# A change to a kernel

A Trainium2 kernel in raw Bass. Each change is traced through the code before it is run; then its result is given, and at the end why.

## The inputs

From the reference program:

~~~python
kernel_name = 'mk_vit_tower_d1_tok_img512_r4_bef040'
~~~

The reference program's inputs, by name, type and shape:

~~~text
x: float32 [128, 3, 224, 224]
L0_tok_W: float32 [128, 2352]
L0_tok_b: float32 [128]
L0_tok_class_token: float32 [1, 128]
L0_tok_pos_embed: float32 [65, 128]
L0_attn_W_ih: float32 [512, 128]
L0_attn_W_hh: float32 [512, 128]
L0_attn_b_ih: float32 [512]
L0_attn_b_hh: float32 [512]
L0_ffn_router_w: float32 [16, 128]
L0_ffn_router_b: float32 [16]
L0_ffn_w1: float32 [16, 512, 128]
L0_ffn_b1: float32 [16, 512]
L0_ffn_w2: float32 [16, 128, 512]
L0_ffn_b2: float32 [16, 128]
~~~

## The kernel

This version passes the check below. Parts that the changes do not touch are left out, as marked.

~~~python
from contextlib import ExitStack
import numpy as np
import concourse.bass as bass
from concourse import mybir
P = 128
B, C, IMG, GRID, HID = 128, 3, 224, 8, 128
PATCH = IMG // GRID
IN_D = C * PATCH * PATCH
T = GRID * GRID + 1
KC = IN_D // P
KREST = IN_D - KC * P
KBIAS = 64
KS = 11
E, FF = 16, 512
FC = FF // P
TOKENS = T * B
HALVES = 2
ROWS = HALVES * P
CAP = TOKENS + ROWS
TILES_B = (2 * TOKENS - E) // ROWS + E
ROW = HID + 2
EPS = 1e-5
W_SCALE = 1024.0
G_SCALE = 256.0
E_SCALE = 256.0
PIECE = 256
PIECES = E * 2 * FF // PIECE
UG = 8
SIZES = [8] * 5 + [4] * 5 + [3, 2]
NX = 4
NPOS = 4
NY = 8
NP = 18
PACK = 4
NO_ROW = float(1 << 20)
CT = 5
NO = 8
C_ID, C_TRI, C_ONE, C_IOTA, C_EBASE, C_TOK, C_BSC, C_POW, C_J = np.cumsum([0, P, P, P, UG * E, E, T, 4, 1]).tolist()
C_END = C_J + 1
def constants():
# ... lines 41 to 44 left out
    c[:, C_IOTA:C_EBASE] = np.tile(np.arange(E) - E, UG)
# ... lines 46 to 51 left out
def tower(nc, x, w, w_rest, cls, pos, w_ih, w_hh, b_ih, b_hh, rw, rb, we, b1, b2, const, out):
    F32, F16, I32 = mybir.dt.float32, mybir.dt.float16, mybir.dt.int32
    ALU, ACT, AX = mybir.AluOpType, mybir.ActivationFunctionType, mybir.AxisListType
    ctx = ExitStack()
    with ctx:
        def sb(name, shape, dt=F32):
            return ctx.enter_context(nc.sbuf_tensor(name, shape, dt))
        def sem(name):
            return ctx.enter_context(nc.semaphore(name))
        sent = nc.dram_tensor("sent", [E * CAP + ROWS, ROW], F32, kind="Internal").ap()
        back = nc.dram_tensor("back", [2 * TOKENS, HID], F32, kind="Internal").ap()
        cst = sb("cst", [P, C_END])
        ident16 = sb("ident16", [P, P], F16)
        tri16 = sb("tri16", [P, P], F16)
        ones16 = sb("ones16", [P, P], F16)
        patches = sb("patches", [P, NX, KC + 1, P])
# ... lines 68 to 75 left out
        rws = sb("rws", [HID, E])
        rbs = sb("rbs", [P, UG, E])
        ex_hi = sb("ex_hi", [P, E, 2, FF], F16)
        ex_lo = sb("ex_lo", [P, E, 2, FF], F16)
        ex_raw = sb("ex_raw", [P, 4, PIECE])
# ... lines 81 to 90 left out
        shift2 = sb("shift2", [P, 2])
# ... lines 92 to 95 left out
        wih_lo = sb("wih_lo", [HID, 4, HID], F16)
        whh_hi = sb("whh_hi", [HID, 4, HID], F16)
        whh_lo = sb("whh_lo", [HID, 4, HID], F16)
        gate = sb("gate", [HID, 4, B])
        c2 = sb("c2", [HID, B])
        ca = sb("ca", [HID, B])
        cb = sb("cb", [HID, B])
        tc = sb("tc", [HID, B])
        h2 = sb("h2", [HID, 2, B])
        h2_hi = sb("h2_hi", [HID, 2, B], F16)
        h2_lo = sb("h2_lo", [HID, 2, B], F16)
        h1 = sb("h1", [P, T, HID])
        yn = sb("yn", [P, NY, HID])
        ynT = sb("ynT", [HID, 2, B])
        pay = sb("pay", [P, NP, ROW])
        lg = sb("lg", [P, T, E])
# ... lines 112 to 123 left out
        count = sb("count", [P, E])
# ... lines 125 to 134 left out
        def part(words):
            used[0] += words
            return arena[:, used[0] - words:used[0]]
        xt = [part(HALVES * ROW).rearrange("p (a w) -> p a w", a=HALVES) for _ in range(4)]
# ... lines 139 to 141 left out
        xTs = [part(ROWS).bitcast(F16) for _ in range(2)]
# ... lines 143 to 146 left out
        bank = [ctx.enter_context(nc.psum_tensor(f"bank{i}", [P, 512], F32)) for i in range(8)]
        ps_tok = bank[0:2]
        ps_gate = bank[2:4]
        ps_T, ps_h, ps_logit, ps_rank = bank[4:8]
        ps_down = bank[0:2]
        ps_in = [b[:, 0:ROWS].bitcast(F16) for b in bank[6:8]]
        def ps_up(n, half):
            return bank[2 + 2 * (n % 2) + half]
        first_in = sem("first_in")
# ... lines 156 to 165 left out
        veps_done, rstd_done, shift_done = sem("veps_done"), sem("rstd_done"), sem("shift_done")
        xT_ps, xT_hi_done, xT_lo_done = sem("xT_ps"), sem("xT_hi_done"), sem("xT_lo_done")
        gates_ps, gates_done = sem("gates_ps"), sem("gates_done")
        ca_done, cb_done, c_done = sem("ca_done"), sem("cb_done"), sem("c_done")
        tc_done, h_hi_done, h_done, h_lo_done = sem("tc_done"), sem("h_hi_done"), sem("h_done"), sem("h_lo_done")
        h_ps, h1_done = sem("h_ps"), sem("h1_done")
        yn_done = sem("yn_done")
        pay_hi, pay_lo = sem("pay_hi"), sem("pay_lo")
        yT_ps, yT_done = sem("yT_ps"), sem("yT_done")
        logit_ps = sem("logit_ps")
        r_dve, r_rank = sem("r_dve"), sem("r_rank")
        ids_done = sem("ids_done")
        sent_done = [sem(f"sent_done{i}") for i in range(NP)]
        ex_in = [sem(f"ex_in{i}") for i in range(4)]
        ex_hi_done, ex_lo_done = sem("ex_hi_done"), sem("ex_lo_done")
# ... lines 181 to 183 left out
        pads_sp, pads_act = sem("pads_sp"), sem("pads_act")
        xt_in = [sem(f"xt_in{i}") for i in range(4)]
        b2_in = [sem(f"b2_in{i}") for i in range(4)]
        in_ps, in_done = sem("in_ps"), sem("in_done")
        up_ps, gelu_done, hhi_done, hlo_done = sem("up_ps"), sem("gelu_done"), sem("hhi_done"), sem("hlo_done")
        down_ps, y_done = sem("down_ps"), sem("y_done")
        tagged, dst_done = sem("tagged"), sem("dst_done")
# ... lines 191 to 193 left out
        add_a, add_b = sem("add_a"), sem("add_b")
        out_done = sem("out_done")
        N_FIRST, N_CONST = 6, 3
        R_MASK, R = 13, 17
        GROUPS = len(SIZES)
        STARTS = np.cumsum([0] + SIZES).tolist()
        LAST_SLOT = T - 1 + 6
        def slots_a(eng, step, last=LAST_SLOT):
            for n in range(-5, last + 1):
                step(n)
        def slots_b(eng, step):
            for n in range(-3, TILES_B + 3):
                step(n)
        def place(t):
            g = max(i for i in range(GROUPS) if STARTS[i] <= t)
            return g, t - STARTS[g]
        def group_starting(n):
            for g in range(GROUPS):
                if STARTS[g + 1] - 1 + 3 == n:
                    return g, STARTS[g], SIZES[g]
            return None
        def quick(g):
            return SIZES[g] < UG
        def ready(g):
            return STARTS[g + 1] - 1 + 3 + (1 if quick(g) else 3)
        def send_slots():
            slots, n, room = {}, 0, 0
            for t in range(T):
                first = ready(place(t)[0]) + 1
                if first > n:
                    n, room = first, 1
                if room == 0:
                    n, room = n + 1, (2 if n % 2 else 1) if t >= STARTS[4] else 1
                slots.setdefault(n, []).append(t)
                room -= 1
            return slots
        def through(eng, s, t):
            eng.wait_ge(s, (t + 1))
        def norms(n):
            there = [k for k, t in ((0, n + 2), (1, n - 1)) if 0 <= t <= T - 1]
            return slice(there[0], there[-1] + 1) if there else None
        def normed(n):
            return (n + 3)
        def rows_of(region, row):
            return region[bass.ds(row, ROWS), :].rearrange("(p a) w -> p a w", a=HALVES)
        def rows_sent(eng, t):
            eng.wait_ge(sent_done[t % NP], (t // NP + 1) * 32)
        def patches_in(eng, t):
            eng.wait_ge(x_in[(t - 1) % NX], ((t - 1) // NX + 1) * 32)
# ... lines 243 to 245 left out
            def load_patches(t):
                q = (t - 1) % NX
                row = (t - 1) * IN_D
                sp.dma_start(xraw[q][:, 0:KC, :],
                             x[bass.ds(row, KC * P), :].rearrange("(p c) b -> p c b", c=KC)
                             ).then_inc(x_in[q], 16)
                sp.dma_start(xraw[q][0:KREST, KC, :], x[bass.ds(row + KC * P, KREST), :]
                             ).then_inc(x_in[q], 16)
# ... lines 254 to 259 left out
            def step(n):
                t = n + 6
                if 2 <= t <= T - 1:
                    if t <= NX:
                        sp.wait_ge(ones_in, t)
                    else:
                        sp.wait_ge(tok_done, (t - NX))
                        sp.wait_ge(lo_done, (t - NX))
                    load_patches(t)
                t = n + 4
                if 0 <= t <= T - 1:
                    if t >= NPOS:
                        through(sp, h0_done, t - NPOS)
                    sp.dma_start(posr[:, t % NPOS, :],
                                 pos[bass.ds(t, 1), :].rearrange("a h -> (a h)").partition_broadcast(P)
                                 ).then_inc(pos_in[t % NPOS], 16)
                if n == -3:
                    for dst, src in ((rws[:, :], rw), (rbs[:, :, :], rb.partition_broadcast(P)), (b1s[:, :], b1)):
                        sp.dma_start(dst, src).then_inc(const_in, 16)
                if 0 <= n <= PIECES - 1:
                    if n >= 4:
                        through(sp, ex_lo_done, n - 4)
                    sp.dma_start(ex_raw[:, n % 4, :], we[:, bass.ds(n * PIECE, PIECE)]
                                 ).then_inc(ex_in[n % 4], 16)
# ... lines 284 to 313 left out
            def load(m):
                q = m % NX
                if m >= NX:
                    sp.wait_ge(add_b, (m - NX + 1) * CT)
                sp.dma_start(bk[q], back.rearrange("(b r) h -> b r h", r=2 * T)
                             [:, m * 2 * CT:(m + 1) * 2 * CT, :]).then_inc(bk_in[q], 16)
# ... lines 320 to 328 left out
        def _(act):
# ... lines 330 to 340 left out
            def split(t, a, b):
                q, r = (t - 1) % NX, (t - 1) % 2
                return act.activation(xhi[r][:, a:b, :], xraw[q][:, a:b, :], ACT.Copy)
            def recurrent_weights():
                act.wait_ge(first_in, 16 * N_FIRST)
                act.activation(wih_hi[:, :, :], wih, ACT.Copy, scale=G_SCALE)
                act.activation(whh_hi[:, :, :], whh, ACT.Copy, scale=0.5 * G_SCALE)
                act.activation(ident16[:, :], cst[:, C_ID:C_TRI], ACT.Copy)
                act.activation(tri16[:, :], cst[:, C_TRI:C_ONE], ACT.Copy)
                act.activation(ones16[:, :], cst[:, C_ONE:C_IOTA], ACT.Copy).then_inc(setup_act, 1)
            def step(n):
                if 0 <= n <= T - 1:
                    through(act, gates_ps, n)
                    if n == 0:
                        act.wait_ge(setup_dve, 4)
                    for g in range(4):
                        last = act.activation(gate[:, g, :], ps_gate[n % 2][:, g * B:(g + 1) * B], ACT.Tanh,
                                              bias=lbias[:, 2, g:g + 1],
                                              scale=(1.0 if g == 2 else 0.5) / G_SCALE)
                    last.then_inc(gates_done, 1)
                t = n - 2
                if 0 <= t <= T - 1:
                    through(act, yT_ps, t)
                    if t >= 2:
                        through(act, logit_ps, t - 2)
                    act.activation(ynT[:, t % 2, :], ps_T[:, P:2 * P], ACT.Copy).then_inc(yT_done, 1)
                t = n + 4
                halved = 1 <= t <= T - 1
                if halved:
                    patches_in(act, t)
                    if t > 2:
                        act.wait_ge(tok_done, (t - 2))
                    split(t, 0, KS // 2)
                if 0 <= n <= T - 1:
                    through(act, c_done, n)
                    act.activation(tc[:, :], c2[:, :], ACT.Tanh, scale=0.5).then_inc(tc_done, 1)
                if halved:
                    split(t, KS // 2, KS).then_inc(hi_done, 1)
                if n == -3:
                    recurrent_weights()
                t = n - 1
                if 0 <= t <= T - 1:
                    through(act, shift_done, t)
                    if t >= NY:
                        through(act, pay_lo, t - NY)
                        through(act, yT_ps, t - NY)
                    act.activation(yn[:, t % NY, :], h1[:, t, :], ACT.Identity, bias=shift2[:, t % 2:t % 2 + 1],
                                   scale=rstd[:, 1:2]).then_inc(yn_done, 1)
                t = n + 2
                if 0 <= t <= T - 1:
                    through(act, xT_ps, t)
                    if t >= 2:
                        through(act, gates_ps, t - 2)
                    act.activation(xT_hi[:, t % 2, :], ps_T[:, 0:P], ACT.Copy).then_inc(xT_hi_done, 1)
                t = n - 2
                if 0 <= t <= T - 1:
                    if t >= NP:
                        rows_sent(act, t - NP)
                    through(act, yn_done, t)
                    act.activation(pay[:, t % NP, 0:HID].bitcast(F16)[:, 0:HID], yn[:, t % NY, :],
                                   ACT.Copy).then_inc(pay_hi, 1)
                if 0 <= n <= PIECES - 1:
                    act.wait_ge(ex_in[n % 4], (n // 4 + 1) * 16)
                    flat_hi = ex_hi[:, :, :, :].rearrange("p e m f -> p (e m f)")
                    piece = ex_raw[:, n % 4, :]
                    act.activation(flat_hi[:, bass.ds(n * PIECE, PIECE)], piece, ACT.Copy, scale=E_SCALE)
                    act.activation(piece, piece, ACT.Copy, scale=E_SCALE).then_inc(ex_hi_done, 1)
# ... lines 408 to 415 left out
            def gelu(n, half, e):
                act.wait_ge(up_ps, 2 * n + half + 1)
                up = ps_up(n, half)
                for i in range(2):
                    cols = slice(i * ROWS, (i + 1) * ROWS)
                    last = act.activation(up[:, cols], up[:, cols], ACT.Gelu,
                                          bias=b1s[:, bass.ds(e * FC + 2 * half + i, 1)], scale=1.0 / E_SCALE)
                last.then_inc(gelu_done, 1)
            def round_off(n, half):
                act.wait_ge(gelu_done, 2 * n + half + 1)
                if n >= 4:
                    through(act, down_ps, n - 4)
                act.activation(hhi[n % 4][:, half * 512:(half + 1) * 512], ps_up(n, half)[:, :],
                               ACT.Copy).then_inc(hhi_done, 1)
# ... lines 430 to 443 left out
        def _(dve):
            for q in range(NX):
                dve.memset(xraw[q][KBIAS // 2:KBIAS, KC, :], 0.0)
                dve.memset(xraw[q][KBIAS:KBIAS + 1, KC, :], 1.0).then_inc(ones_in, 1)
            dve.memset(c2[:, :], 0.0)
            dve.memset(h2_hi[:, 1, :], 0.0)
            dve.memset(h2_lo[:, 1, :], 0.0)
            dve.memset(pad[:, :, :], 0.0).then_inc(setup_dve, 1)
# ... lines 452 to 457 left out
            def constants_in():
                dve.wait_ge(first_in, 16 * N_FIRST)
                dve.tensor_copy(count[:, :], cst[:, C_EBASE:C_TOK])
                dve.tensor_copy(tag[:, :, 0], cst[:, C_TOK:C_BSC])
                dve.tensor_tensor(lbias[:, 2, :], lbias[:, 0, :], lbias[:, 1, :], ALU.add).then_inc(setup_dve, 1)
                dve.wait_ge(setup_dve, 3)
                dve.tensor_tensor(lbias[:, 2, :], lbias[:, 2, :], cst[:, C_BSC:C_POW], ALU.mult).then_inc(setup_dve, 1)
                dve.wait_ge(setup_act, 3)
                dve.scalar_tensor_tensor(wih_lo[:, :, :].rearrange("p a b -> p (a b)"),
                                         wih.rearrange("p a b -> p (a b)"), G_SCALE,
                                         wih_hi[:, :, :].rearrange("p a b -> p (a b)"), ALU.mult,
                                         ALU.subtract).then_inc(setup_dve, 1)
                dve.scalar_tensor_tensor(whh_lo[:, :, :].rearrange("p a b -> p (a b)"),
                                         whh.rearrange("p a b -> p (a b)"), 0.5 * G_SCALE,
                                         whh_hi[:, :, :].rearrange("p a b -> p (a b)"), ALU.mult,
                                         ALU.subtract).then_inc(setup_dve, 1)
            def step(n):
                t = n + 1
                if 0 <= t <= T - 1:
                    through(dve, xT_hi_done, t)
                    dve.tensor_tensor(xT_lo[:, t % 2, :], ps_T[:, 0:P], xT_hi[:, t % 2, :],
                                      ALU.subtract).then_inc(xT_lo_done, 1)
                at = group_starting(n)
                if at:
                    route_logits(*at)
                t0, t1 = n + 2, n - 1
                pre, post = 0 <= t0 <= T - 1, 0 <= t1 <= T - 1
                if pre:
# ... lines 486 to 515 left out
                    dve.tensor_scalar(veps[:, both], mv[:, both, 1], EPS, None, ALU.add).then_inc(veps_done, 1)
                if 0 <= n <= T - 1:
                    through(dve, gates_done, n)
                    dve.scalar_tensor_tensor(ca[:, :], gate[:, 1, :], 1.0, c2[:, :], ALU.add,
                                             ALU.mult).then_inc(ca_done, 1)
                    dve.scalar_tensor_tensor(cb[:, :], gate[:, 0, :], 1.0, gate[:, 2, :], ALU.add,
                                             ALU.mult).then_inc(cb_done, 1)
                if both:
                    dve.wait_ge(rstd_done, normed(n))
                if post:
                    dve.scalar_tensor_tensor(shift2[:, t1 % 2:t1 % 2 + 1], mv[:, 1, 0:1], -1.0, rstd[:, 1:2], ALU.mult,
                                             ALU.mult).then_inc(shift_done, 1)
                if 0 <= n <= T - 1:
                    through(dve, cb_done, n)
                    through(dve, ca_done, n)
                    dve.scalar_tensor_tensor(c2[:, :], ca[:, :], 0.5, cb[:, :], ALU.mult, ALU.add).then_inc(c_done, 1)
                if at:
                    route_first(*at)
                    if quick(at[0]):
                        route_second(*at)
                before = group_starting(n - 1)
                if before and not quick(before[0]):
                    route_second(*before)
                if pre:
                    if t0 >= 2:
                        through(dve, xT_ps, t0 - 2)
                    dve.tensor_scalar(xn[:, t0 % 2, :], src0, mv[:, 0, 0:1], rstd[:, 0:1], ALU.subtract,
                                      ALU.mult).then_inc(xn_done, 1)
                if 0 <= n <= T - 1:
                    through(dve, tc_done, n)
                    dve.scalar_tensor_tensor(h2_hi[:, n % 2, :], gate[:, 3, :], 1.0, tc[:, :], ALU.add,
                                             ALU.mult).then_inc(h_hi_done, 1)
                    dve.scalar_tensor_tensor(h2[:, n % 2, :], gate[:, 3, :], 1.0, tc[:, :], ALU.add,
                                             ALU.mult).then_inc(h_done, 1)
                t = n + 4
                if 1 <= t <= T - 1:
                    q, r = (t - 1) % NX, (t - 1) % 2
                    dve.wait_ge(hi_done, t)
                    dve.tensor_tensor(xlo[r][:, :, :], xraw[q][:, 0:KS, :], xhi[r][:, :, :],
                                      ALU.subtract).then_inc(lo_done, 1)
                if 0 <= n <= T - 1:
                    through(dve, h_hi_done, n)
                    through(dve, h_done, n)
                    dve.tensor_tensor(h2_lo[:, n % 2, :], h2[:, n % 2, :], h2_hi[:, n % 2, :],
                                      ALU.subtract).then_inc(h_lo_done, 1)
                if n == -3:
                    constants_in()
                for g in range(GROUPS):
                    if ready(g) == n:
                        route_slots(g, STARTS[g], SIZES[g])
            class Group:
                def __init__(self, g, t0, m, count):
                    self.g, self.m, self.count = g, m, count
                    self.L = lg[:, t0:t0 + m, :]
                    self.D, self.K, self.L2, self.iota = (
                        a[:, 0:m, :] for a in (below, cand, rest, cst[:, C_IOTA:C_EBASE].rearrange(
                            "p (t e) -> p t e", e=E)))
                    self.OH = [oh[:, k, 0:m, :] for k in range(2)]
                    self.most = [top[:, k, t0:t0 + m] for k in range(2)]
                    self.which = (tag[:, t0:t0 + m, 1], second[:, 0:m])
                def by(self, ins):
                    ins.then_inc(r_dve, 1)
                    self.count += 1
                def seen(self):
                    dve.wait_ge(r_dve, self.g * R + self.count)
                def wide(self, row):
                    return row.unsqueeze(2).to_broadcast([P, self.m, E])
                def find(self, k, q):
                    self.by(dve.tensor_reduce(self.most[k], q, AX.X, ALU.max))
                    self.seen()
                    self.by(dve.tensor_tensor(self.D, q, self.wide(self.most[k]), ALU.subtract))
                    self.seen()
                    self.by(dve.scalar_tensor_tensor(lines(self.K), lines(self.D), 0.0, lines(self.iota),
                                                     ALU.is_ge, ALU.mult))
                    self.seen()
                    self.by(dve.tensor_reduce(self.which[k], self.K, AX.X, ALU.min))
                    self.seen()
                    self.by(dve.tensor_tensor(self.OH[k], self.iota, self.wide(self.which[k]), ALU.is_equal))
                    self.seen()
            def lines(a):
                return a.rearrange("p t e -> p (t e)")
            def route_logits(g, t0, m):
                dve.wait_ge(logit_ps, (t0 + m))
                if g == 0:
                    dve.wait_ge(const_in, 16 * N_CONST)
                else:
                    dve.wait_ge(r_dve, g * R)
                dve.tensor_tensor(lg[:, t0:t0 + m, :], ps_logit[:, 0:m * E].rearrange("p (t e) -> p t e", e=E),
                                  rbs[:, 0:m, :], ALU.add).then_inc(r_dve, 1)
            def route_first(g, t0, m):
                r = Group(g, t0, m, 1)
                r.seen()
                r.find(0, r.L)
                r.by(dve.scalar_tensor_tensor(lines(r.L2), lines(r.OH[0]), -1e30, lines(r.L), ALU.mult, ALU.add))
                assert r.count == 7
            def route_second(g, t0, m):
                r = Group(g, t0, m, 7)
                r.seen()
                r.find(1, r.L2)
                r.by(dve.tensor_tensor(mask16[:, 0:m, :], r.OH[0], r.OH[1], ALU.add))
                assert r.count == R_MASK
            def route_slots(g, t0, m):
                r = Group(g, t0, m, R_MASK)
                dve.wait_ge(r_rank, (g + 1))
                r.by(dve.tensor_tensor(rank[:, 0:m, :], ps_rank[:, 0:m * E].rearrange("p (t e) -> p t e", e=E),
                                       count[:, :].unsqueeze(1).to_broadcast([P, m, E]), ALU.add))
                r.seen()
                r.by(dve.tensor_tensor(count[:, :], count[:, :], ps_rank[:, m * E:(m + 1) * E], ALU.add))
                r.by(dve.tensor_tensor(own[:, :, 0:m, :], rank[:, 0:m, :].unsqueeze(1).to_broadcast([P, 2, m, E]),
                                       oh[:, :, 0:m, :], ALU.mult))
                r.seen()
                if g >= 1:
                    dve.wait_ge(ids_done, g)
                r.by(dve.tensor_reduce(slotf[:, :, 0:m], own[:, :, 0:m, :], AX.X, ALU.add))
                assert r.count == R
            slots_a(dve, step)
            done = [0]
            def by(ins):
                ins.then_inc(plan, 1)
                done[0] += 1
            def seen():
                dve.wait_ge(plan, done[0])
# ... lines 638 to 680 left out
            def remainder(n, half):
                dve.wait_ge(hhi_done, 2 * n + half + 1)
                cols = slice(half * 512, (half + 1) * 512)
                dve.tensor_tensor(hlo[n % 4][:, cols], ps_up(n, half)[:, :], hhi[n % 4][:, cols],
                                  ALU.subtract).then_inc(hlo_done, 1)
            def step_b(n):
                j = n + 1
                if 0 <= j <= TILES_B - 1:
                    through(dve, in_ps, j)
                    if j >= 2:
                        dve.wait_ge(up_ps, 2 * (j - 2) + 2)
                    dve.tensor_copy(xTs[j % 2], ps_in[j % 2]).then_inc(in_done, 1)
                j = n - 3
                if 0 <= j <= TILES_B - 1:
                    through(dve, down_ps, j)
# ... lines 696 to 699 left out
                                                 "p (a h) -> p a h", a=HALVES), 1.0 / E_SCALE,
                                             b2r[:, j % 4, :].unsqueeze(1).to_broadcast([P, HALVES, HID]), ALU.mult,
                                             ALU.add).then_inc(y_done, 1)
                j = n - 1
                if 0 <= j <= TILES_B - 1:
                    remainder(j, 0)
                if 0 <= n <= TILES_B - 1:
# ... lines 707 to 715 left out
            def below_most():
                dve.tensor_tensor(lg[:, :, :], lg[:, :, :], top[:, 0, :].unsqueeze(2).to_broadcast([P, T, E]),
                                  ALU.subtract).then_inc(under, 1)
                dve.tensor_tensor(top[:, 1, :], top[:, 1, :], top[:, 0, :], ALU.subtract).then_inc(under, 1)
# ... lines 720 to 738 left out
        def _(pool):
            sends = send_slots()
            def step(n):
                both = norms(n)
                if both:
                    pool.wait_ge(veps_done, normed(n))
                    if n - 1 >= 1:
                        through(pool, yn_done, n - 2)
                    pool.tensor_tensor(rstd[:, both], veps[:, both],
                                       cst[:, C_POW:C_POW + 1].to_broadcast([P, both.stop - both.start]),
                                       ALU.pow).then_inc(rstd_done, 1)
                piece = n - 1
                if 0 <= piece <= PIECES - 1:
                    through(pool, ex_hi_done, piece)
                    flat_hi = ex_hi[:, :, :, :].rearrange("p e m f -> p (e m f)")
                    flat_lo = ex_lo[:, :, :, :].rearrange("p e m f -> p (e m f)")
                    here = bass.ds(piece * PIECE, PIECE)
                    pool.tensor_tensor(flat_lo[:, here], ex_raw[:, piece % 4, :], flat_hi[:, here],
                                       ALU.subtract).then_inc(ex_lo_done, 1)
                t = n - PACK
                if 0 <= t <= T - 1:
                    halves = pay[:, t % NP, 0:HID].bitcast(F16)
                    through(pool, pay_hi, t)
                    pool.tensor_tensor(halves[:, HID:2 * HID], yn[:, t % NY, :], halves[:, 0:HID],
                                       ALU.subtract).then_inc(pay_lo, 1)
                for g in range(GROUPS):
                    if ready(g) + 1 == n:
                        pool.wait_ge(r_dve, (g + 1) * R)
                        if g >= 4:
                            for k in range(STARTS[g - 4], STARTS[g - 3]):
                                rows_sent(pool, k)
                        m = SIZES[g]
                        pool.tensor_copy(slot_own[:, g % 4, :, 0:m], slotf[:, :, 0:m]).then_inc(ids_done, 1)
                for t in sends.get(n, ()):
                    g, col = place(t)
                    pool.tensor_copy(pay[:, t % NP, HID:ROW].bitcast(I32),
                                     tag[:, t, :].bitcast(I32)).then_inc(tagged, 1)
                    pool.wait_ge(ids_done, (g + 1))
                    through(pool, tagged, t)
                    through(pool, pay_lo, t)
                    for k in range(2):
                        pool.indirect_dma_start(
                            sent, bass.IndirectOffsetOnAxis(ap=slot_own[:, g % 4, k, col:col + 1], axis=0),
                            pay[:, t % NP, :], None, bounds_check=E * CAP - 1, oob_is_err=False
                        ).then_inc(sent_done[t % NP], 16)
            slots_a(pool, step, max(sends))
            pool.wait_ge(plan_done, 1)
            for n in range(TILES_B):
                through(pool, dst_done, n)
                through(pool, y_done, n)
                for k in range(HALVES):
                    pool.indirect_dma_start(back, bass.IndirectOffsetOnAxis(ap=dsti[n % NO][:, k:k + 1], axis=0),
                                            yo[n % NO][:, k, :], None, bounds_check=2 * TOKENS - 1,
                                            oob_is_err=False).then_inc(y_out[n % NO], 16)
        @block.tensor
        def _(pe):
# ... lines 795 to 807 left out
            def step(n):
# ... lines 809 to 829 left out
                if 0 <= t <= T - 1:
                    through(pe, yn_done, t)
                    if 0 <= t + 3 <= T - 1:
                        through(pe, xT_lo_done, t + 3)
                    if t >= 1:
                        through(pe, yT_done, t - 1)
                    pe.transpose(ps_T[:, P:2 * P], yn[:, t % NY, :], ident).then_inc(yT_ps, 1)
                t = n + 1
                if 0 <= t <= T - 1:
                    through(pe, xT_lo_done, t)
# ... lines 840 to 878 left out
                if 0 <= t <= T - 1:
                    through(pe, yT_done, t)
                    g, col = place(t)
                    if t == 0:
                        pe.wait_ge(const_in, 16 * N_CONST)
                    elif col == 0:
                        pe.wait_ge(r_dve, (g - 1) * R + 1)
                    pe.matmul(ps_logit[:, col * E:(col + 1) * E], ynT[:, t % 2, :], rws[:, :], start=True,
                              stop=True).then_inc(logit_ps, 1)
            slots_a(pe, step)
            pe.wait_ge(plan_diagonals, 2)
# ... lines 890 to 896 left out
            def step_b(n):
                j = n + 1
                if 0 <= j <= TILES_B - 1:
                    pe.wait_ge(xt_in[j % 4], (j // 4 + 1) * 16)
                    if j >= 2:
                        through(pe, in_done, j - 2)
                    for a in range(HALVES):
                        parts = xt[j % 4][:, a, 0:HID].bitcast(F16)
                        for k in range(2):
                            last = pe.transpose(ps_in[j % 2][:, k * ROWS + a * P:k * ROWS + (a + 1) * P],
                                                parts[:, k * P:(k + 1) * P], ident16[:, :])
                    last.then_inc(in_ps, 1)
                if 0 <= n <= TILES_B - 1:
                    pe.reg_load(expert[n % 4], tabi[0:1, 0, n:n + 1])
# ... lines 911 to 939 left out
def kernel(**inputs):
# ... lines 941 to 943 left out
    def whole(v):
        return np.ascontiguousarray(v)
# ... lines 946 to 968 left out
    args = {k: nc.dram_tensor(f"in_{k}", list(v.shape), mybir.dt.from_np(v.dtype), kind="ExternalInput").ap()
            for k, v in arrays.items()}
    out = nc.dram_tensor("out_tower", [B, T, HID], mybir.dt.float32, kind="ExternalOutput").ap()
# ... lines 972 to 975 left out
~~~

## The check

Each version is built for the chip and then run in the instruction-level simulator with its race detector on. The run must end, and the outputs must be finite and agree with the reference within bounds. A version can fail by a data race, a semaphore race, a deadlock, NaN or inf, wrong values, a read of memory that it has not written, or a refusal by the build. The simulator fills memory that was never written with NaN and refuses most reads of bytes that still belong to an earlier tile.

## Change 1, to the kernel above

~~~diff
--- before.py
+++ after.py
@@ -10,7 +10,7 @@
 KC = IN_D // P
 KREST = IN_D - KC * P
 KBIAS = 64
-KS = 11
+KS = 8
 E, FF = 16, 512
 FC = FF // P
 TOKENS = T * B
@@ -29,9 +29,7 @@
 SIZES = [8] * 5 + [4] * 5 + [3, 2]
 NX = 4
 NPOS = 4
-NY = 8
-NP = 18
-PACK = 4
+NP = 24
 NO_ROW = float(1 << 20)
 CT = 5
 NO = 8
@@ -96,16 +94,15 @@
         wih_lo = sb("wih_lo", [HID, 4, HID], F16)
         whh_hi = sb("whh_hi", [HID, 4, HID], F16)
         whh_lo = sb("whh_lo", [HID, 4, HID], F16)
-        gate = sb("gate", [HID, 4, B])
-        c2 = sb("c2", [HID, B])
-        ca = sb("ca", [HID, B])
-        cb = sb("cb", [HID, B])
+        gate = sb("gate", [HID, 5, B])
+        GATE_AT = (1, 0, 4, 2)
+        c2 = gate[:, 3, :]
+        cab = sb("cab", [HID, 2, B])
         tc = sb("tc", [HID, B])
         h2 = sb("h2", [HID, 2, B])
         h2_hi = sb("h2_hi", [HID, 2, B], F16)
         h2_lo = sb("h2_lo", [HID, 2, B], F16)
         h1 = sb("h1", [P, T, HID])
-        yn = sb("yn", [P, NY, HID])
         ynT = sb("ynT", [HID, 2, B])
         pay = sb("pay", [P, NP, ROW])
         lg = sb("lg", [P, T, E])
@@ -149,7 +146,9 @@
         ps_gate = bank[2:4]
         ps_T, ps_h, ps_logit, ps_rank = bank[4:8]
         ps_down = bank[0:2]
-        ps_in = [b[:, 0:ROWS].bitcast(F16) for b in bank[6:8]]
+        def ps_logits(g, a, b):
+            return ps_logit[:, (g % 2 * UG + a) * E:(g % 2 * UG + b) * E]
+        ps_in = [b[:, 0:ROWS] for b in bank[6:8]]
         def ps_up(n, half):
             return bank[2 + 2 * (n % 2) + half]
         first_in = sem("first_in")
@@ -166,11 +165,10 @@
         veps_done, rstd_done, shift_done = sem("veps_done"), sem("rstd_done"), sem("shift_done")
         xT_ps, xT_hi_done, xT_lo_done = sem("xT_ps"), sem("xT_hi_done"), sem("xT_lo_done")
         gates_ps, gates_done = sem("gates_ps"), sem("gates_done")
-        ca_done, cb_done, c_done = sem("ca_done"), sem("cb_done"), sem("c_done")
+        cab_done, c_done = sem("cab_done"), sem("c_done")
         tc_done, h_hi_done, h_done, h_lo_done = sem("tc_done"), sem("h_hi_done"), sem("h_done"), sem("h_lo_done")
         h_ps, h1_done = sem("h_ps"), sem("h1_done")
         yn_done = sem("yn_done")
-        pay_hi, pay_lo = sem("pay_hi"), sem("pay_lo")
         yT_ps, yT_done = sem("yT_ps"), sem("yT_done")
         logit_ps = sem("logit_ps")
         r_dve, r_rank = sem("r_dve"), sem("r_rank")
@@ -184,7 +182,7 @@
         pads_sp, pads_act = sem("pads_sp"), sem("pads_act")
         xt_in = [sem(f"xt_in{i}") for i in range(4)]
         b2_in = [sem(f"b2_in{i}") for i in range(4)]
-        in_ps, in_done = sem("in_ps"), sem("in_done")
+        in_ps, in_hi, in_done = sem("in_ps"), sem("in_hi"), sem("in_done")
         up_ps, gelu_done, hhi_done, hlo_done = sem("up_ps"), sem("gelu_done"), sem("hhi_done"), sem("hlo_done")
         down_ps, y_done = sem("down_ps"), sem("y_done")
         tagged, dst_done = sem("tagged"), sem("dst_done")
@@ -207,15 +205,12 @@
         def place(t):
             g = max(i for i in range(GROUPS) if STARTS[i] <= t)
             return g, t - STARTS[g]
-        def group_starting(n):
-            for g in range(GROUPS):
-                if STARTS[g + 1] - 1 + 3 == n:
-                    return g, STARTS[g], SIZES[g]
-            return None
         def quick(g):
             return SIZES[g] < UG
+        def starting(g):
+            return STARTS[g + 1] - 1 + 3
         def ready(g):
-            return STARTS[g + 1] - 1 + 3 + (1 if quick(g) else 3)
+            return starting(g) + (2 if quick(g) else 4)
         def send_slots():
             slots, n, room = {}, 0, 0
             for t in range(T):
@@ -354,7 +349,7 @@
                     if n == 0:
                         act.wait_ge(setup_dve, 4)
                     for g in range(4):
-                        last = act.activation(gate[:, g, :], ps_gate[n % 2][:, g * B:(g + 1) * B], ACT.Tanh,
+                        last = act.activation(gate[:, GATE_AT[g], :], ps_gate[n % 2][:, g * B:(g + 1) * B], ACT.Tanh,
                                               bias=lbias[:, 2, g:g + 1],
                                               scale=(1.0 if g == 2 else 0.5) / G_SCALE)
                     last.then_inc(gates_done, 1)
@@ -373,7 +368,7 @@
                     split(t, 0, KS // 2)
                 if 0 <= n <= T - 1:
                     through(act, c_done, n)
-                    act.activation(tc[:, :], c2[:, :], ACT.Tanh, scale=0.5).then_inc(tc_done, 1)
+                    act.activation(tc[:, :], c2, ACT.Tanh, scale=0.5).then_inc(tc_done, 1)
                 if halved:
                     split(t, KS // 2, KS).then_inc(hi_done, 1)
                 if n == -3:
@@ -381,10 +376,9 @@
                 t = n - 1
                 if 0 <= t <= T - 1:
                     through(act, shift_done, t)
-                    if t >= NY:
-                        through(act, pay_lo, t - NY)
-                        through(act, yT_ps, t - NY)
-                    act.activation(yn[:, t % NY, :], h1[:, t, :], ACT.Identity, bias=shift2[:, t % 2:t % 2 + 1],
+                    if t >= NP:
+                        rows_sent(act, t - NP)
+                    act.activation(pay[:, t % NP, 0:HID], h1[:, t, :], ACT.Identity, bias=shift2[:, t % 2:t % 2 + 1],
                                    scale=rstd[:, 1:2]).then_inc(yn_done, 1)
                 t = n + 2
                 if 0 <= t <= T - 1:
@@ -392,13 +386,6 @@
                     if t >= 2:
                         through(act, gates_ps, t - 2)
                     act.activation(xT_hi[:, t % 2, :], ps_T[:, 0:P], ACT.Copy).then_inc(xT_hi_done, 1)
-                t = n - 2
-                if 0 <= t <= T - 1:
-                    if t >= NP:
-                        rows_sent(act, t - NP)
-                    through(act, yn_done, t)
-                    act.activation(pay[:, t % NP, 0:HID].bitcast(F16)[:, 0:HID], yn[:, t % NY, :],
-                                   ACT.Copy).then_inc(pay_hi, 1)
                 if 0 <= n <= PIECES - 1:
                     act.wait_ge(ex_in[n % 4], (n // 4 + 1) * 16)
                     flat_hi = ex_hi[:, :, :, :].rearrange("p e m f -> p (e m f)")
@@ -445,7 +432,7 @@
             for q in range(NX):
                 dve.memset(xraw[q][KBIAS // 2:KBIAS, KC, :], 0.0)
                 dve.memset(xraw[q][KBIAS:KBIAS + 1, KC, :], 1.0).then_inc(ones_in, 1)
-            dve.memset(c2[:, :], 0.0)
+            dve.memset(c2, 0.0)
             dve.memset(h2_hi[:, 1, :], 0.0)
             dve.memset(h2_lo[:, 1, :], 0.0)
             dve.memset(pad[:, :, :], 0.0).then_inc(setup_dve, 1)
@@ -477,9 +464,9 @@
                     through(dve, xT_hi_done, t)
                     dve.tensor_tensor(xT_lo[:, t % 2, :], ps_T[:, 0:P], xT_hi[:, t % 2, :],
                                       ALU.subtract).then_inc(xT_lo_done, 1)
-                at = group_starting(n)
-                if at:
-                    route_logits(*at)
+                for g in range(GROUPS):
+                    if starting(g) == n:
+                        route_logits(g, STARTS[g], SIZES[g])
                 t0, t1 = n + 2, n - 1
                 pre, post = 0 <= t0 <= T - 1, 0 <= t1 <= T - 1
                 if pre:
@@ -516,26 +503,15 @@
                     dve.tensor_scalar(veps[:, both], mv[:, both, 1], EPS, None, ALU.add).then_inc(veps_done, 1)
                 if 0 <= n <= T - 1:
                     through(dve, gates_done, n)
-                    dve.scalar_tensor_tensor(ca[:, :], gate[:, 1, :], 1.0, c2[:, :], ALU.add,
-                                             ALU.mult).then_inc(ca_done, 1)
-                    dve.scalar_tensor_tensor(cb[:, :], gate[:, 0, :], 1.0, gate[:, 2, :], ALU.add,
-                                             ALU.mult).then_inc(cb_done, 1)
+                    dve.scalar_tensor_tensor(cab[:, :, :], gate[:, 0:2, :], 1.0, gate[:, 3:5, :], ALU.add,
+                                             ALU.mult).then_inc(cab_done, 1)
+                    through(dve, cab_done, n)
+                    dve.scalar_tensor_tensor(c2, cab[:, 0, :], 0.5, cab[:, 1, :], ALU.mult, ALU.add).then_inc(c_done, 1)
                 if both:
                     dve.wait_ge(rstd_done, normed(n))
                 if post:
                     dve.scalar_tensor_tensor(shift2[:, t1 % 2:t1 % 2 + 1], mv[:, 1, 0:1], -1.0, rstd[:, 1:2], ALU.mult,
                                              ALU.mult).then_inc(shift_done, 1)
-                if 0 <= n <= T - 1:
-                    through(dve, cb_done, n)
-                    through(dve, ca_done, n)
-                    dve.scalar_tensor_tensor(c2[:, :], ca[:, :], 0.5, cb[:, :], ALU.mult, ALU.add).then_inc(c_done, 1)
-                if at:
-                    route_first(*at)
-                    if quick(at[0]):
-                        route_second(*at)
-                before = group_starting(n - 1)
-                if before and not quick(before[0]):
-                    route_second(*before)
                 if pre:
                     if t0 >= 2:
                         through(dve, xT_ps, t0 - 2)
@@ -543,26 +519,32 @@
                                       ALU.mult).then_inc(xn_done, 1)
                 if 0 <= n <= T - 1:
                     through(dve, tc_done, n)
-                    dve.scalar_tensor_tensor(h2_hi[:, n % 2, :], gate[:, 3, :], 1.0, tc[:, :], ALU.add,
+                    dve.scalar_tensor_tensor(h2_hi[:, n % 2, :], gate[:, 2, :], 1.0, tc[:, :], ALU.add,
                                              ALU.mult).then_inc(h_hi_done, 1)
-                    dve.scalar_tensor_tensor(h2[:, n % 2, :], gate[:, 3, :], 1.0, tc[:, :], ALU.add,
+                    dve.scalar_tensor_tensor(h2[:, n % 2, :], gate[:, 2, :], 1.0, tc[:, :], ALU.add,
                                              ALU.mult).then_inc(h_done, 1)
+                    through(dve, h_hi_done, n)
+                    through(dve, h_done, n)
+                    dve.tensor_tensor(h2_lo[:, n % 2, :], h2[:, n % 2, :], h2_hi[:, n % 2, :],
+                                      ALU.subtract).then_inc(h_lo_done, 1)
                 t = n + 4
                 if 1 <= t <= T - 1:
                     q, r = (t - 1) % NX, (t - 1) % 2
                     dve.wait_ge(hi_done, t)
                     dve.tensor_tensor(xlo[r][:, :, :], xraw[q][:, 0:KS, :], xhi[r][:, :, :],
                                       ALU.subtract).then_inc(lo_done, 1)
-                if 0 <= n <= T - 1:
-                    through(dve, h_hi_done, n)
-                    through(dve, h_done, n)
-                    dve.tensor_tensor(h2_lo[:, n % 2, :], h2[:, n % 2, :], h2_hi[:, n % 2, :],
-                                      ALU.subtract).then_inc(h_lo_done, 1)
                 if n == -3:
                     constants_in()
                 for g in range(GROUPS):
                     if ready(g) == n:
                         route_slots(g, STARTS[g], SIZES[g])
+                for g in range(GROUPS):
+                    pieces = (route_first, route_first_mask, route_second, route_second_mask)
+                    if quick(g) and 0 <= n - starting(g) <= 1:
+                        for route in pieces[2 * (n - starting(g)):2 * (n - starting(g)) + 2]:
+                            route(g, STARTS[g], SIZES[g])
+                    elif not quick(g) and 0 <= n - starting(g) <= 3:
+                        pieces[n - starting(g)](g, STARTS[g], SIZES[g])
             class Group:
                 def __init__(self, g, t0, m, count):
                     self.g, self.m, self.count = g, m, count
@@ -587,7 +569,7 @@
                     self.seen()
                     self.by(dve.scalar_tensor_tensor(lines(self.K), lines(self.D), 0.0, lines(self.iota),
                                                      ALU.is_ge, ALU.mult))
-                    self.seen()
+                def mask(self, k):
                     self.by(dve.tensor_reduce(self.which[k], self.K, AX.X, ALU.min))
                     self.seen()
                     self.by(dve.tensor_tensor(self.OH[k], self.iota, self.wide(self.which[k]), ALU.is_equal))
@@ -600,18 +582,25 @@
                     dve.wait_ge(const_in, 16 * N_CONST)
                 else:
                     dve.wait_ge(r_dve, g * R)
-                dve.tensor_tensor(lg[:, t0:t0 + m, :], ps_logit[:, 0:m * E].rearrange("p (t e) -> p t e", e=E),
+                dve.tensor_tensor(lg[:, t0:t0 + m, :], ps_logits(g, 0, m).rearrange("p (t e) -> p t e", e=E),
                                   rbs[:, 0:m, :], ALU.add).then_inc(r_dve, 1)
             def route_first(g, t0, m):
                 r = Group(g, t0, m, 1)
                 r.seen()
                 r.find(0, r.L)
+            def route_first_mask(g, t0, m):
+                r = Group(g, t0, m, 4)
+                r.seen()
+                r.mask(0)
                 r.by(dve.scalar_tensor_tensor(lines(r.L2), lines(r.OH[0]), -1e30, lines(r.L), ALU.mult, ALU.add))
-                assert r.count == 7
             def route_second(g, t0, m):
                 r = Group(g, t0, m, 7)
                 r.seen()
                 r.find(1, r.L2)
+            def route_second_mask(g, t0, m):
+                r = Group(g, t0, m, 10)
+                r.seen()
+                r.mask(1)
                 r.by(dve.tensor_tensor(mask16[:, 0:m, :], r.OH[0], r.OH[1], ALU.add))
                 assert r.count == R_MASK
             def route_slots(g, t0, m):
@@ -689,7 +678,7 @@
                     through(dve, in_ps, j)
                     if j >= 2:
                         dve.wait_ge(up_ps, 2 * (j - 2) + 2)
-                    dve.tensor_copy(xTs[j % 2], ps_in[j % 2]).then_inc(in_done, 1)
+                    dve.tensor_copy(xTs[j % 2][:, 0:ROWS], ps_in[j % 2]).then_inc(in_hi, 1)
                 j = n - 3
                 if 0 <= j <= TILES_B - 1:
                     through(dve, down_ps, j)
@@ -700,6 +689,11 @@
                                                  "p (a h) -> p a h", a=HALVES), 1.0 / E_SCALE,
                                              b2r[:, j % 4, :].unsqueeze(1).to_broadcast([P, HALVES, HID]), ALU.mult,
                                              ALU.add).then_inc(y_done, 1)
+                j = n + 1
+                if 0 <= j <= TILES_B - 1:
+                    through(dve, in_hi, j)
+                    dve.tensor_tensor(xTs[j % 2][:, ROWS:2 * ROWS], ps_in[j % 2], xTs[j % 2][:, 0:ROWS],
+                                      ALU.subtract).then_inc(in_done, 1)
                 j = n - 1
                 if 0 <= j <= TILES_B - 1:
                     remainder(j, 0)
@@ -739,6 +733,14 @@
         def _(pool):
             sends = send_slots()
             def step(n):
+                piece = n - 1
+                if 0 <= piece <= PIECES - 1:
+                    through(pool, ex_hi_done, piece)
+                    flat_hi = ex_hi[:, :, :, :].rearrange("p e m f -> p (e m f)")
+                    flat_lo = ex_lo[:, :, :, :].rearrange("p e m f -> p (e m f)")
+                    here = bass.ds(piece * PIECE, PIECE)
+                    pool.tensor_tensor(flat_lo[:, here], ex_raw[:, piece % 4, :], flat_hi[:, here],
+                                       ALU.subtract).then_inc(ex_lo_done, 1)
                 both = norms(n)
                 if both:
                     pool.wait_ge(veps_done, normed(n))
@@ -747,35 +749,24 @@
                     pool.tensor_tensor(rstd[:, both], veps[:, both],
                                        cst[:, C_POW:C_POW + 1].to_broadcast([P, both.stop - both.start]),
                                        ALU.pow).then_inc(rstd_done, 1)
-                piece = n - 1
-                if 0 <= piece <= PIECES - 1:
-                    through(pool, ex_hi_done, piece)
-                    flat_hi = ex_hi[:, :, :, :].rearrange("p e m f -> p (e m f)")
-                    flat_lo = ex_lo[:, :, :, :].rearrange("p e m f -> p (e m f)")
-                    here = bass.ds(piece * PIECE, PIECE)
-                    pool.tensor_tensor(flat_lo[:, here], ex_raw[:, piece % 4, :], flat_hi[:, here],
-                                       ALU.subtract).then_inc(ex_lo_done, 1)
-                t = n - PACK
-                if 0 <= t <= T - 1:
-                    halves = pay[:, t % NP, 0:HID].bitcast(F16)
-                    through(pool, pay_hi, t)
-                    pool.tensor_tensor(halves[:, HID:2 * HID], yn[:, t % NY, :], halves[:, 0:HID],
-                                       ALU.subtract).then_inc(pay_lo, 1)
                 for g in range(GROUPS):
                     if ready(g) + 1 == n:
                         pool.wait_ge(r_dve, (g + 1) * R)
                         if g >= 4:
                             for k in range(STARTS[g - 4], STARTS[g - 3]):
                                 rows_sent(pool, k)
-                        m = SIZES[g]
+                        m, a = SIZES[g], STARTS[g] % NP
                         pool.tensor_copy(slot_own[:, g % 4, :, 0:m], slotf[:, :, 0:m]).then_inc(ids_done, 1)
+                        for k in range(STARTS[g], STARTS[g + 1]):
+                            if k >= NP:
+                                rows_sent(pool, k - NP)
+                        pool.tensor_copy(pay[:, a:a + m, HID:ROW], tag[:, STARTS[g]:STARTS[g + 1], :]
+                                         ).then_inc(tagged, 1)
                 for t in sends.get(n, ()):
                     g, col = place(t)
-                    pool.tensor_copy(pay[:, t % NP, HID:ROW].bitcast(I32),
-                                     tag[:, t, :].bitcast(I32)).then_inc(tagged, 1)
                     pool.wait_ge(ids_done, (g + 1))
-                    through(pool, tagged, t)
-                    through(pool, pay_lo, t)
+                    through(pool, tagged, g)
+                    through(pool, yn_done, t)
                     for k in range(2):
                         pool.indirect_dma_start(
                             sent, bass.IndirectOffsetOnAxis(ap=slot_own[:, g % 4, k, col:col + 1], axis=0),
@@ -833,7 +824,7 @@
                         through(pe, xT_lo_done, t + 3)
                     if t >= 1:
                         through(pe, yT_done, t - 1)
-                    pe.transpose(ps_T[:, P:2 * P], yn[:, t % NY, :], ident).then_inc(yT_ps, 1)
+                    pe.transpose(ps_T[:, P:2 * P], pay[:, t % NP, 0:HID], ident).then_inc(yT_ps, 1)
                 t = n + 1
                 if 0 <= t <= T - 1:
                     through(pe, xT_lo_done, t)
@@ -881,9 +872,9 @@
                     g, col = place(t)
                     if t == 0:
                         pe.wait_ge(const_in, 16 * N_CONST)
-                    elif col == 0:
-                        pe.wait_ge(r_dve, (g - 1) * R + 1)
-                    pe.matmul(ps_logit[:, col * E:(col + 1) * E], ynT[:, t % 2, :], rws[:, :], start=True,
+                    elif col == 0 and g >= 2:
+                        pe.wait_ge(r_dve, (g - 2) * R + 1)
+                    pe.matmul(ps_logits(g, col, col + 1), ynT[:, t % 2, :], rws[:, :], start=True,
                               stop=True).then_inc(logit_ps, 1)
             slots_a(pe, step)
             pe.wait_ge(plan_diagonals, 2)
@@ -901,10 +892,7 @@
                     if j >= 2:
                         through(pe, in_done, j - 2)
                     for a in range(HALVES):
-                        parts = xt[j % 4][:, a, 0:HID].bitcast(F16)
-                        for k in range(2):
-                            last = pe.transpose(ps_in[j % 2][:, k * ROWS + a * P:k * ROWS + (a + 1) * P],
-                                                parts[:, k * P:(k + 1) * P], ident16[:, :])
+                        last = pe.transpose(ps_in[j % 2][:, a * P:(a + 1) * P], xt[j % 4][:, a, 0:HID], ident)
                     last.then_inc(in_ps, 1)
                 if 0 <= n <= TILES_B - 1:
                     pe.reg_load(expert[n % 4], tabi[0:1, 0, n:n + 1])
~~~

### Trace

1. Hunks in order.
- `KS` 11 to 8: `xhi`, `xlo` and the split ranges.
- `NY`, `PACK`, `yn`, `pay_hi`, `pay_lo` go. `NP` goes 18 to 24: `pay` and `sent_done`.
- `gate` gains a fifth row, `GATE_AT` permutes it, `c2` becomes row 3, and `ca`/`cb` become `cab` with `cab_done`.
- `ps_logits` uses two column ranges of bank 6. `ps_in` becomes fp32 in banks 6 and 7, with a new `in_hi`.
- `group_starting` becomes `starting`. `ready` changes from +1/+3 to +2/+4.
- Act writes the normalised row straight into `pay`.
- DVE: one `cab` operation, `c2` and `h2_lo` earlier, and routing in four pieces placed after `route_slots`.
- Phase B: `xTs` is filled by a copy and a subtract.
- Pool: piece work moves first, and tags are copied per group.
- PE: transposes read `pay` and fp32 `xt`. The logits wait becomes `(g - 2) * R + 1`.

2. `KS`: the splits are 0:4 and 4:8, and `xlo` covers 0:8. The matmuls that consume them lie in left-out lines. The visible producer and subtract agree on `KS`.

3. Gates: are the operands paired correctly? `GATE_AT = (1, 0, 4, 2)` puts old gate 0 in row 1, gate 1 in row 0, gate 2 in row 4 and gate 3 in row 2. `gate[:, 0:2, :]` with `gate[:, 3:5, :]` gives (gate1+1)*c2 and (gate0+1)*gate2. `c2 = cab0*0.5 + cab1` matches the old formula. `through(dve, cab_done, n)` covers the same-engine read after write, and both h operations now read row 2.

4. `pay` reuse: group 0 has starting 10 and ready 14, so token 0 is sent in slot 15 and early tokens in slot t+15. Act writes token t in slot t+1 after `rows_sent(act, t - NP)`. Token 24 is written in slot 25 and needs token 0, sent in slot 15. Token 64 in slot 65 needs token 40, sent around slot 52. No cycle appears there. Could PE still be reading the old row? Act itself has waited `yT_ps` for it in the `ynT` copy, long before.

5. Tag copy: `a = STARTS[g] % NP` gives 0, 8, 16, 0, 8, 16, 20, 0, 4, 8, 12, 15. The largest end is 20+4 = 24, so no slice wraps. Its `rows_sent(pool, k - NP)` waits concern sends that Pool issued earlier; group 3 in slot 39 needs tokens 0 to 7, sent by slot 22. The sends wait for `tagged` at g+1 and `yn_done` at t+1.

6. Phase B input: `ps_in` is 256 fp32 columns, 1024 bytes, within one bank. DVE writes hi into columns 0:256 of the fp16 buffer and lo into 256:512, the halves the old transposes produced. The subtract takes one PSUM and one SBUF input, which the PSUM page permits. It waits `in_hi` at j+1, and PE reuses the bank only after `in_done`.

7. Logits bank: groups g and g+1 now occupy different columns of the same bank 6, with PE waiting only for `route_logits(g - 2)`. The Trainium skill's PSUM page says disjoint columns of one bank and quadrant still collide between engines. Does something else order PE's first matmul of g+1 behind DVE's read of g? That depends on PE's slot for the logits, set in left-out lines of `step`. This stays possible, not established.

8. Routing counts for a large group. `route_logits` leaves 1. `find` adds 3, giving 4. `route_first_mask` starts at 4, adds 2 and then 1, giving 7. `route_second` gives 10. `route_second_mask` gives 13 = `R_MASK`. `route_slots` adds 4, giving 17 = `R`. For group 0 these fall in slots 10, 10, 11, 12, 13 and 14; group 1 starts in slot 18. The counts agree.

9. Small groups: does each finish before the next starts? `route_logits` waits `dve.wait_ge(r_dve, g * R)`, so `route_slots(g - 1)` must precede it on the DVE queue. STARTS is 0, 8, 16, 24, 32, 40, 44, 48, 52, 56, 60, 63, 65.
- Group 5: starting 46, ready 48; group 6 starts at 50. In order.
- Group 9: starting 62, ready 64; group 10 starts at 65. In order.
- Group 10: starting = 63-1+3 = 65, and ready = 65+2 = 67.
- Group 11: starting = 65-1+3 = 67.

Group 11's logits and group 10's slots therefore share slot 67.

10. Order inside `step(67)` on DVE: the loop `if starting(g) == n: route_logits(...)` stands near the top, right after the `xT_lo` block. The loop `if ready(g) == n: route_slots(...)` stands near the end. So `route_logits(11)` comes first and waits `r_dve` >= 11*17 = 187. Groups 0 to 9 have contributed 170. Group 10 has contributed 1 in slot 65 for the logits, reached 7 in slot 65 after first and mask, and 13 in slot 66 after second and mask. The semaphore stands at 183.

The four missing increments are exactly those of `route_slots(10)`, which sit behind the wait on the same queue. Every printed increment of `r_dve` is issued by DVE (`by` and `route_logits`). In the old code quick `ready` was starting+1 = 66, so `route_slots(10)` was issued before slot 67. The extra slot in `ready` removes that.

11. Does the block spread? Pool at slot `ready(10) + 1` = 68 waits `r_dve` >= 187, so it stops too. Phase B needs DVE past `slots_a`, so the kernel cannot end. Slot 67 is within `LAST_SLOT` = 70 and no runtime value affects it.

12. Weighing: the bank-6 sharing could be reported earlier, but its ordering rests on unseen PE lines. The self-wait on DVE in slot 67, 183 against 187, holds on every schedule. The forecast is a deadlock at the last routing group.

Verdict before the run: it deadlocks (chance of passing: 3 in 100).

### Result

The version deadlocked.

~~~text
DeadlockException: Deadlock detected!
simulate(): machine quiescent with 8 timeline(s) still parked — deadlock:
  Core 0: DVE waits for an instruction of its own.
  Core 0: DVE is stuck at I-10154 (TensorTensor, kernel.py:585): r_dve (Sem143) is 81 and must be >= 85. DVE I-10154 (TensorTensor, kernel.py:585) would add 1, but DVE is stuck at it; 122 more instructions would add to it.
  Core 0: PE is stuck at I-18012 (EventSemaphore, just before kernel.py:868): xn_done (Sem119) is 48 and must be >= 49. DVE I-10177 (TensorScalarPtr, kernel.py:518) would add 1, but comes 12 instructions after I-10154, where DVE is stuck; 16 more instructions would add to it.
  Core 0: PL is stuck at I-13067 (EventSemaphore, just before kernel.py:749): veps_done (Sem123) is 48 and must be >= 49. DVE I-10169 (TensorScalarPtr, kernel.py:503) would add 1, but comes 8 instructions after I-10154, where DVE is stuck; 19 more instructions would add to it.
  Core 0: SP is stuck at I-462 (EventSemaphore, just before kernel.py:244): tok_done (Sem117) is 49 and must be >= 50. PE I-18089 (Matmult, kernel.py:797) would add 1, but comes 68 instructions after I-18012, where PE is stuck; 14 more instructions would add to it.
  Core 0: ACT is stuck at I-4296 (Activation, kernel.py:371): c_done (Sem132) is 46 and must be >= 47. DVE I-10173 (TensorScalarPtr, kernel.py:509) would add 1, but comes 10 instructions after I-10154, where DVE is stuck; 18 more instructions would add to it.
~~~

## Trying a fix

DVE stops at line 585, the add of `route_logits`, with `r_dve` at 81 and 85 required. 85 is 5 * `R`, so this is group 5, not the group 11 of steps 9 to 11. 81 is 4 * 17 + 13: group 4 has its mask but lacks the four increments of `route_slots(4)`. The new `ready` puts them in slot 42 + 4 = 46, which is also `starting(5)`, and `route_slots` stands later in `step`. Groups 10 and 11 meet likewise in slot 67. The other engines wait behind DVE. A repair that keeps the waits and the issue order must give every group's `ready` a slot before the next `starting`: the next size must exceed 4 after a large group and 2 after a small one. Regrouping supplies that without moving waits against left-out PE lines. No tag slice may cross `NP`.

~~~diff
--- before.py
+++ after.py
@@ -27,5 +27,5 @@
 PIECES = E * 2 * FF // PIECE
 UG = 8
-SIZES = [8] * 5 + [4] * 5 + [3, 2]
+SIZES = [8] * 5 + [5, 3, 4, 4, 3, 3, 3]
 NX = 4
 NPOS = 4
~~~

Slots from group 4 on are ready 46, 49, 52, 56, 60, 63, 66, 69, against next starts 47, 50, 54, 58, 61, 64, 67, so both self-waits go. The sizes still total 65 in twelve groups; tag slices start at 16, 21, 0, 4, 8, 11, 14 and none wraps. Sends end in slot 71, and ID reuse finds earlier sends issued. Left-out PE lines likely follow `SIZES`. Phase B has not yet run and could hide another fault. Chance of passing: 77 in 100.

The patched version failed with a data race.

~~~text
PsumBankConflict: PSUM bank conflict (core 0): PE WRITE(bank6) and the earlier DVE READ(bank6) both use PSUM bank 6, partitions 0-31, and nothing orders them: the earlier instruction is DVE instruction #1218 and engine PE is only synchronized with DVE instructions through #1213. Two engines may not access one 2048-byte PSUM bank within the same 32-partition quadrant at the same time, reads included and whether or not their bytes overlap (here partitions 0-127 on DVE and 0-127 on PE): the bank is one single-ported RAM per partition and the hardware does not arbitrate. On trn2 the NEFF runs to completion and NRT reports TRAINIUM_NC_ERROR_TYPE_PSUM_COLLISION (NRT_EXEC_COMPLETED_WITH_ERR, code 1004), a colliding read can return corrupted data and a colliding Activation or DVE write is mostly dropped; measured for every pairing of a PE write, an Activation read or write and a DVE read or write in one block, clean across quadrants and across banks. Order the two with a semaphore wait, or put them on different banks. (neuron-cc's scheduler fences such pairs, in a pass concourse does not run
~~~

### A second try, on top of the first

The run got past the self-wait; a fault it hid now shows: the collision step 7 left open. PE writes bank 6 while DVE instruction #1218, earlier and reading that bank, is known to PE only through #1213. The message is cut and names no source line; the printed pair is likely PE's first `ps_logits` matmul of group g and DVE's `route_logits(g - 1)`. `ps_logits` gives them disjoint columns, but both lie in bank 6 on all partitions, and PE now waits only for `(g - 2) * R + 1`. The Trainium skill's PSUM page makes the unit bank and quadrant, not bytes. A repair must put the read of g - 1 before that matmul. All eight banks have names and users, so the wait returns to `(g - 1) * R + 1`, its value in the passing version.

~~~diff
--- before.py
+++ after.py
@@ -873,6 +873,6 @@
                     if t == 0:
                         pe.wait_ge(const_in, 16 * N_CONST)
-                    elif col == 0 and g >= 2:
-                        pe.wait_ge(r_dve, (g - 2) * R + 1)
+                    elif col == 0:
+                        pe.wait_ge(r_dve, (g - 1) * R + 1)
                     pe.matmul(ps_logits(g, col, col + 1), ynT[:, t % 2, :], rws[:, :], start=True,
                               stop=True).then_inc(logit_ps, 1)
~~~

Group g's first matmul now follows the DVE read of group g - 1, and that read already waits for all matmuls of its own group, so both directions in bank 6 are ordered. `route_logits` keeps its place near the top of the DVE slot, as in the passing version, and `route_slots(g - 2)` ends in an earlier slot, so no cycle is expected. Phase B's `ps_in` reuse waits `in_done`. Its new fp32 input path and Pool's merged tag copy remain the risk. Chance of passing: 79 in 100.

The patched version passed the check.

The run confirms that regrouping plus the nearer PE wait passes; the patched version was not run on a chip. Both faults are cured. That the conflict's pair was the two logits instructions was inferred, with PE's slots left out, and no run tested the wait without the regrouping. The patch keeps two of the five groups of 4. `ps_logits` still alternates between the two column ranges, but PE no longer starts a group before DVE has read the previous one. Issuing `route_logits` after `route_slots` in the slot might also remove the first fault; that was not run. The first try's "Sends end in slot 71" is off by one: `room` is computed from the old `n`, so tokens 62, 63 and 64 go in slots 70, 71 and 72. The Pool loop runs to `max(sends)`, so it covers slot 72.

## Why change 1 failed

An engine's queue runs in order, so a wait on increments that stand behind it on the same queue never ends; the Trainium skill's PSUM page calls the VectorE queue strict FIFO, so a chip should hang too (not run). The passing kernel had `ready(4)` = 45, one slot ahead of `starting(5)`.

The second fault has its own rule: two engines need an order within one bank and quadrant, even on disjoint columns. There the PE wait for `route_logits(g - 1)` protected the read before the change.

The trace in hindsight. The mechanism in step 10 is the real one, but it was placed at the wrong group. Step 9 asked whether each small group finishes before the next and began at group 5, never setting group 4's `ready` against group 5's `starting`.

- Step 10, "So `route_logits(11)` comes first" describes a slot never reached; its 183 against 187 is sound arithmetic for a later stop.
- Step 12, "in slot 67, 183 against 187": the first stop is slot 46.
- Step 12, "a deadlock at the last routing group": it is group 5 of 0 to 11.
- Step 11, Pool stopping on 187 in slot 68: it stopped on `veps_done` 49, in slot 46.

Step 7 rightly kept the bank-6 sharing open. Once the deadlock was gone, the run reported a conflict in that bank.

To carry over. When a stage is moved a slot later in a software pipeline, compare each group's last slot with the next group's first slot for every adjacent pair, above all where the group size changes. Where they meet or cross, check the issue order against any wait on the same engine's own semaphore. When a buffer is doubled inside one PSUM bank and the same quadrants, keep the two engines' accesses ordered, or put the halves in different banks: separate columns do not replace the order.
